# A change to a kernel

A Trainium2 kernel in raw Bass. Each change is traced through the code before it is run; then its result is given, and at the end why.

## The inputs

From the reference program:

~~~python
kernel_name = 'mk_decoder_postln_d1_seqx_r8_4095b5'
~~~

The reference program's inputs, by name, type and shape:

~~~text
x: float32 [64, 128, 128]
ctx_1024: float32 [64, 120, 128]
L0_attn_Wq: float32 [128, 128]
L0_attn_bq: float32 [128]
L0_attn_Wk: float32 [128, 128]
L0_attn_bk: float32 [128]
L0_attn_Wv: float32 [128, 128]
L0_attn_bv: float32 [128]
L0_attn_Wo: float32 [128, 128]
L0_attn_bo: float32 [128]
L0_xattn_ln_m_g: float32 [128]
L0_xattn_ln_m_b: float32 [128]
L0_xattn_ln_l_g: float32 [128]
L0_xattn_ln_l_b: float32 [128]
L0_xattn_Wq: float32 [128, 1024]
L0_xattn_Wkv: float32 [128, 2048]
L0_xattn_Wout: float32 [1024, 128]
L0_ffn_gate_w: float32 [8, 128]
L0_ffn_w_gate: float32 [8, 128, 176]
L0_ffn_w_up: float32 [8, 128, 176]
L0_ffn_w_down: float32 [8, 176, 128]
L0_ffn_sw_gate: float32 [128, 352]
L0_ffn_sw_up: float32 [128, 352]
L0_ffn_sw_down: float32 [352, 128]
~~~

## The kernel

This version passes the check below. Parts that the changes do not touch are left out, as marked.

~~~python
from contextlib import ExitStack
import concourse.bass as bass
from concourse import mybir
F32 = mybir.dt.float32
F32R = mybir.dt.float32r
ALU = mybir.AluOpType
ACT = mybir.ActivationFunctionType
AX = mybir.AxisListType.X
P = 128
EXPERTS = 8
B = 64
S = 128
D = 128
C = 120
H = 16
EPS = 1e-5
def wait(engine, semaphore, count):
    if not isinstance(count, int) or count > 0:
        engine.wait_ge(semaphore, count)
def wait_apart(engine, opened, *waits):
    waits = [(semaphore, count if isinstance(count, int) else engine.to_reg(count)) for semaphore, count in waits]
    engine.wait_ge(opened, 1)
    for semaphore, count in waits:
        wait(engine, semaphore, count)
def pipelined(engine, step, count=B, head=4, tail=4):
# ... lines 26 to 32 left out
def there(s, count=B):
    return not isinstance(s, int) or 0 <= s < count
def landed(s, parity):
    return (s - parity) * 8 + 16
class Room:
    def __init__(self, nc, stack, tag):
        self.nc, self.stack, self.tag = nc, stack, tag
    def sbuf(self, name, shape, dtype=F32):
        return self.stack.enter_context(self.nc.sbuf_tensor(f"{self.tag}_{name}", shape, dtype))
    def psum(self, name, shape):
        return self.stack.enter_context(self.nc.psum_tensor(f"{self.tag}_{name}", shape, F32))
    def sem(self, name):
        return self.stack.enter_context(self.nc.semaphore(f"{self.tag}_{name}"))
def constants(nc, ident, tri):
    with ExitStack() as stack:
        room = Room(nc, stack, "const")
# ... lines 49 to 52 left out
        def _(pool):
            nc.gpsimd.memset(ident[:], 0.0).then_inc(filled, 1)
            nc.gpsimd.memset(tri[:], 1.0).then_inc(filled, 1)
# ... lines 56 to 61 left out
class LaterWeights:
    def __init__(self, nc, stack, gains, w_q, w_kv, w_out, gate_w, w_gate, w_up, w_down, sw_gate, sw_up, sw_down):
        room = Room(nc, stack, "w")
        I = w_q.shape[1]
        F, FS = w_gate.shape[2], sw_gate.shape[1]
        FE = EXPERTS * F
        FA = FE + FS
# ... lines 69 to 75 left out
        self.rows = room.sbuf("rows", [P, 2, FA])
# ... lines 77 to 84 left out
    def load(self, sp):
        gains, w_q, w_kv, w_out, gate_w, w_gate, w_up, w_down, sw_gate, sw_up, sw_down = self.sources
        sp.dma_start(self.wq[:], w_q).then_inc(self.attention_loaded, 16)
        sp.dma_start(self.wkv[:], w_kv).then_inc(self.attention_loaded, 16)
        sp.dma_start(self.wo[:], w_out.rearrange("(j p) d -> p j d", p=P)).then_inc(self.attention_loaded, 16)
        for n, g in enumerate(gains):
            sp.dma_start(self.gain[:, n:n + 1], g.rearrange("(d o) -> d o", o=1)).then_inc(self.gains_loaded, 16)
        sp.dma_start(self.gw_rows[:], gate_w).then_inc(self.gate_loaded, 16)
        for n, (w, sw) in enumerate(((w_gate, sw_gate), (w_up, sw_up))):
            sp.dma_start(self.rows[:, n, 0:self.FE].rearrange("p (e f) -> p e f", f=self.F),
                         w.rearrange("e d f -> d e f")).then_inc(self.mlps_loaded, 16)
            sp.dma_start(self.rows[:, n, self.FE:self.FA], sw).then_inc(self.mlps_loaded, 16)
        full, at = self.FS // P, self.expert_blocks
        sp.dma_start(self.down[:, 0:at, :], w_down.rearrange("e f d -> (e f) d").rearrange("(n p) d -> p n d", p=P)
                     ).then_inc(self.down_loaded, 16)
        sp.dma_start(self.down[:, at:at + full, :], sw_down[0:full * P].rearrange("(n p) d -> p n d", p=P)
# ... lines 101 to 107 stand in the diff
    PAIRS = B // 2
    with ExitStack() as stack:
# ... lines 110 to 125 stand in the diff
        numden = room.sbuf("numden", [P, 2, NE, H])
# ... lines 127 to 167 stand in the diff
        def here(s):
            return there(s, PAIRS)
        def rows_of(dram, s, rows):
            return dram[bass.ds(s * 2, 2), rows, :].rearrange("b s d -> s b d")
        @block.sync
        def _(sp):
# ... lines 174 to 218 stand in the diff
                        k_u = qk[:, 1 - par, u, D:QK].rearrange("p (h d) -> p h d", h=H)
                        v_u = v[:, 1 - par, u].rearrange("p (h e) -> p e h", h=H)
                        nc.gpsimd.tensor_tensor(kv[:, u], k_u.unsqueeze(1).broadcast_to([P, E, H, E]),
                                                v_u.unsqueeze(3).broadcast_to([P, E, H, E]), ALU.mult
                                                ).then_inc(kv_ready, 1)
# ... lines 224 to 284 stand in the diff
                        dve.wait_ge(cum_psum, s2 * 2 + u + 1)
                        q_u = qk[:, par, u, 0:D].rearrange("p (o f) -> p o f", o=1).broadcast_to([P, E, D])
                        nc.vector.tensor_tensor(prod[:, u, 0:E].rearrange("p e h d -> p e (h d)"),
                                                ps_cum[:, u, :].rearrange("p (e f) -> p e f", e=E), q_u, ALU.mult
                                                ).then_inc(cum_taken, 1)
# ... lines 290 to 312 stand in the diff
                    wait(dve, x1_ready, (s3 - 1) * 2)
# ... lines 314 to 357 stand in the diff
            pe.wait_ge(w_loaded, 64)
            for n in range(4):
# ... lines 360 to 365 stand in the diff
                    wait(pe, turned_ready, t)
                if here(t):
                    pe.wait_ge(x_loaded[par], landed(t, par))
                    for u in range(2):
                        last = nc.tensor.transpose(ps_t[:, u * S:(u + 1) * S], x_rows[:, par, u, :], ident[:])
                if here(s3):
                    pe.wait_ge(att_ready, s3 + 1)
                    for u in range(2):
                        last = nc.tensor.transpose(ps_t[:, (2 + u) * S:(3 + u) * S],
                                                   att[:, u].rearrange("p h e -> p (h e)"), ident[:])
                if there(t, STEPS):
# ... lines 377 to 386 stand in the diff
                    pe.wait_ge(sum_ready, s3)
                if here(t):
                    for u in range(2):
                        last = nc.tensor.matmul(ps_vy[:, u * D:(u + 1) * D], turned[:, u, :], w[:, QK:3 * D],
                                                start=True, stop=True)
                if here(s3):
# ... lines 393 to 395 left out
                if there(t, STEPS):
                    last.then_inc(vy_psum, 1)
                if here(s1):
                    pe.wait_ge(qk_ready, s1 + 1)
                    wait(pe, den_taken, s1)
                    nc.tensor.matmul(ps_den[:, 0:2 * D], tri[:], qk[:, 1 - par, :, D:QK], start=True, stop=True
                                     ).then_inc(den_psum, 1)
                    for u in range(2):
                        pe.wait_ge(kv_ready, s1 * 2 + u + 1)
                        wait(pe, cum_taken, s1 * 2 - 1 + u)
                        flat = kv[:, u].rearrange("p e h d -> p (e h d)")
                        for n in range(2):
                            last = nc.tensor.matmul(ps_cum[:, u, n * 512:(n + 1) * 512], tri[:],
                                                    flat[:, n * 512:(n + 1) * 512], start=True, stop=True)
                        last.then_inc(cum_psum, 1)
            pipelined(pe, step, PAIRS, 4, 4)
def split_product(nc, out, stationary, moving, first=True, last=True):
# ... lines 413 to 419 stand in the diff
    KT = K // 2
    PAIRS = H // 2
    UNITS = 2 * PAIRS
    ROUNDS = B // 2
    with ExitStack() as stack:
        room = Room(nc, stack, "x")
# ... lines 426 to 430 left out
        nk = room.sbuf("nk", [KT, 2, 2, 2, D])
# ... lines 432 to 439 left out
        probT = room.sbuf("probT", [KT, 2, 2, 2, S])
        outT = room.sbuf("outT", [P, 2, 2, PAIRS // 2, S])
        hsum = room.sbuf("hsum", [P, 2, D])
        stat = room.sbuf("stat", [P, 2, 6])
# ... lines 444 to 450 stand in the diff
        ps_O = room.psum("ps_O", [P, 2, 512])
        ps_G = room.psum("ps_G", [P, 512])
# ... lines 453 to 459 stand in the diff
        kT_psum, kT_ready = room.sem("kT_psum"), room.sem("kT_ready")
        kT_hi_ready, kT_lo_ready = room.sem("kT_hi_ready"), room.sem("kT_lo_ready")
        G_psum, G_hi_ready, G_lo_ready = room.sem("G_psum"), room.sem("G_hi_ready"), room.sem("G_lo_ready")
# ... lines 463 to 467 left out
        sum_ready, stat_ready, mom_ready = room.sem("sum_ready"), room.sem("stat_ready"), room.sem("mom_ready")
        half_ready, vare_ready, rstd_ready = room.sem("half_ready"), room.sem("vare_ready"), room.sem("rstd_ready")
        xnew_ready, x2_ready = room.sem("xnew_ready"), room.sem("x2_ready")
        block = stack.enter_context(nc.Block())
        def rounds(engine, body):
            with engine.Fori(0, ROUNDS // 2) as i:
                for parity in range(2):
# ... lines 475 to 492 stand in the diff
            pool.wait_ge(half_ready, 1)
            pool.sem_inc(x2_ready, 2)
            def split_keys(n, par):
                wait_apart(pool, half_ready, (kT_ready, n + 1))
                nc.gpsimd.tensor_copy(kT_part[0][:, par], kT_full[:]).then_inc(kT_hi_ready, 1)
# ... lines 498 to 509 stand in the diff
                wait_apart(pool, half_ready, (xnew_ready, n + 1))
# ... lines 511 to 519 stand in the diff
            for k in range(2):
                pool.wait_ge(ones_ready, k + 1)
                nc.gpsimd.affine_select(out=view, in_=view, compare_op=ALU.not_equal, fill=1.0, base=-k * EXPERTS,
                                        pattern=[[-1, EXPERTS], [0, later.F]], channel_multiplier=1
                                        ).then_inc(ones_ready, 1)
            pool.wait_ge(ones_ready, 3)
            nc.gpsimd.tensor_copy(later.spread[:], built).then_inc(spread_ready, 1)
            pool.wait_ge(later.mlps_loaded, 64)
            for n, part in enumerate((later.gate_part, later.up_part)):
                nc.gpsimd.tensor_copy(part[0][:], later.rows[:, n, :]).then_inc(part_ready, 1)
# ... lines 530 to 536 left out
        def _(act):
            for n in range(4):
                act.wait_ge(wT_psum, n + 1)
                dst = (wqT, wkT)[n // 2]
                nc.scalar.copy(dst[:, n % 2 * 4:n % 2 * 4 + 4, :], ps_S[:, n % 2, :]).then_inc(wT_ready, 1)
# ... lines 542 to 545 left out
            act.wait_ge(later.attention_loaded, 48)
            nc.scalar.copy(wv_part[0][:], wkv[:, I:2 * I]).then_inc(wv_hi_ready, 1)
            def G_hi(n, pair):
                act.wait_ge(G_psum, n + 1)
                nc.scalar.copy(G_part[0][:, pair], ps_G[:]).then_inc(G_hi_ready, 1)
            def V_copy(n, hf, u, tile):
                act.wait_ge(V_psum, n + 1)
                nc.scalar.copy(V[:, hf, u, tile, :], ps_V[0:KT, :]).then_inc(V_ready, 1)
            def exponentials(n, k):
                act.wait_ge(max_ready, n + 1)
                for h in range(2):
                    nc.scalar.activation(prob[:, k, h, :], ps_S[:, k, h * K:(h + 1) * K], ACT.Exp,
                                         bias=nmax[:, k, h:h + 1], accum_out=total[:, k, h:h + 1]).then_inc(exp_ready, 1)
            def out_copy(u, hf, n):
                act.wait_ge(O_psum, n + 1)
                nc.scalar.copy(outT[:, u, hf], ps_O[:, u, :]).then_inc(outT_ready, 1)
            def body(r, par):
                unit = r * UNITS
                for s in range(UNITS):
                    act.wait_ge(T_psum, unit + s + 1)
                    nc.scalar.copy(probT[:, s % 2], ps_T[0:KT, s % 2, :]).then_inc(probT_ready, 1)
# ... lines 567 to 585 left out
        def _(dve):
# ... lines 587 to 592 left out
            dve.wait_ge(wv_hi_ready, 1)
            nc.vector.tensor_tensor(wv_part[1][:], wkv[:, I:2 * I], wv_part[0][:].bitcast(F32), ALU.subtract
                                    ).then_inc(wv_lo_ready, 1)
            dve.wait_ge(later.gains_loaded, 64)
            def keys(n):
                dve.wait_ge(kT_psum, n + 1)
                wait(dve, kT_lo_ready, n)
                rows = ps_V[:, 0:2 * K].rearrange("p (u k) -> p u k", u=2)
# ... lines 601 to 606 stand in the diff
                                        G_part[0][:, pair].bitcast(F32).rearrange("p h u q -> p (h u q)"), ALU.subtract
                                        ).then_inc(G_lo_ready, 1)
            def maxima(n, k):
# ... lines 610 to 619 left out
            def residual(r):
                dve.wait_ge(y_psum, r + 1)
                dve.wait_ge(x2_ready, r * 2 + 2)
                nc.vector.tensor_tensor(hsum[:].rearrange("p u d -> p (u d)"), ps_G[:, 0:2 * D],
                                        X[:, bass.ds(r * 2 * D, 2 * D)], ALU.add).then_inc(sum_ready, 1)
                dve.wait_ge(sum_ready, r + 2)
                for u in range(2):
                    nc.vector.bn_stats(stat[:, u, :], hsum[:, u, :]).then_inc(stat_ready, 1)
                for u in range(2):
                    wait_apart(dve, wv_hi_ready, (stat_ready, r * 2 + u + 1))
                    nc.vector.bn_aggr(mom[:, u, :], stat[:, u, :]).then_inc(mom_ready, 1)
            def body(r, par):
                unit = r * UNITS
                for s in range(UNITS):
                    if s:
                        normal(unit + s + 1, (s + 1) % 2)
# ... lines 636 to 646 stand in the diff
            dve.sem_inc(sum_ready, 1)
            for k in range(2):
                maxima(k, k)
# ... lines 650 to 653 left out
        def _(pe):
            pe.wait_ge(later.attention_loaded, 48)
# ... lines 656 to 671 left out
                                            wkT[odd:odd + DH, jj, :], start=True, stop=True)
                last.then_inc(M_psum, 1)
# ... lines 674 to 680 stand in the diff
                        last = nc.tensor.transpose(ps_V[:, at:at + KT], nk[:, par, u, tile, :], ident[0:KT, 0:KT])
                last.then_inc(kT_psum, 1)
            def make_G(pair, keys_par, j):
                for h in range(2):
                    last = split_product(nc, ps_G[:, h * 256:(h + 1) * 256], [m[:, 2 * j + h, :] for m in M_part],
                                         [k[:, keys_par, :, C:K] for k in kT_part])
# ... lines 687 to 700 left out
            def body(r, par):
                unit = r * UNITS
                for s in range(UNITS):
# ... lines 704 to 712 left out
                    if u == 0:
                        pe.wait_ge(G_lo_ready, r * PAIRS + ahead + 1)
# ... lines 715 to 718 left out
                    if u == 0:
                        if s == 0:
                            pe.wait_ge(sum_ready, r + 1)
# ... lines 722 to 743 left out
                pe.wait_ge(G_lo_ready, r * PAIRS + 10)
# ... lines 745 to 763 left out
GROUP = 4
# ... lines 765 to 767 left out
def experts(nc, X, ident, later, out):
    FE, FA = later.FE, later.FA
    NB = later.blocks
    NE = later.expert_blocks
    TOP = -16.0
    ROUTE_AT = 8
    STEPS = 21
# ... lines 775 to 777 left out
    rows_of = [min(P, FA - n * P) for n in range(NB)]
    with ExitStack() as stack:
        room = Room(nc, stack, "e")
# ... lines 781 to 787 left out
        shifted, score, rest, equal, order, first, second, both, picked = (
# ... lines 789 to 791 left out
        c_rows = room.sbuf("c_rows", [P, GROUP, 2 * EXPERTS], F32R)
# ... lines 793 to 799 left out
        stat = room.sbuf("stat", [P, GROUP, 6])
        mom = room.sbuf("mom", [P, GROUP, 2])
        vare = room.sbuf("vare", [P, GROUP])
        rstd = room.sbuf("rstd", [P, GROUP])
        half = room.sbuf("half", [P, GROUP])
# ... lines 805 to 811 left out
        half_ready = room.sem("half_ready")
# ... lines 813 to 822 left out
        sum_ready, stat_ready, mom_ready = room.sem("sum_ready"), room.sem("stat_ready"), room.sem("mom_ready")
        vare_ready, rstd_ready, result_ready = room.sem("vare_ready"), room.sem("rstd_ready"), room.sem("result_ready")
# ... lines 825 to 828 left out
        def here(s):
            return there(s, GROUPS)
# ... lines 831 to 842 left out
        def _(pool):
# ... lines 844 to 848 left out
            def hidden_lo(s, n):
                rows = rows_of[n]
# ... lines 851 to 873 left out
        def _(act):
# ... lines 875 to 881 left out
            def hidden_hi(s, n):
                rows = rows_of[n]
# ... lines 884 to 917 left out
        def _(dve):
# ... lines 919 to 955 left out
            def step(t, par):
                s1, s2 = t - 1, t - 2
                for n in range(NB):
# ... lines 959 to 961 left out
                    if here(s1):
                        rows = rows_of[n]
# ... lines 964 to 967 left out
                        first = act_up if n < NE else hidden
# ... lines 969 to 999 left out
                    if ROUTE_AT <= n and here(t):
                        blocks = NB - ROUTE_AT
                        if n == ROUTE_AT:
                            dve.wait_ge(score_ready, t + 1)
                            wait(dve, c_psum, t)
                        first_k, end_k = ((n + i - ROUTE_AT) * len(routing) // blocks for i in range(2))
                        for k in range(first_k, end_k):
                            back, operation = routing[k]
                            dve.wait_ge(routed, t * STEPS + k + 2 - back)
# ... lines 1009 to 1011 left out
        def _(pe):
            pe.wait_ge(later.gate_loaded, 16)
            nc.tensor.transpose(ps_m[:, 0:EXPERTS], later.gw_rows[:], ident[0:EXPERTS, 0:EXPERTS]).then_inc(gw_psum, 1)
            pe.wait_ge(gw_lo_ready, 1)
            pe.wait_ge(down_lo_ready, 2)
            def project_down(s, n):
                rows = rows_of[n]
# ... lines 1019 to 1023 left out
            def spread_weights(s, n, par):
                pe.wait_ge(cT_ready, s + 1)
                wait(pe, scaled_ready, s * NE + n - 1 if n else s * NE)
                nc.tensor.matmul(ps_c[:, n % 2, :], spread[:, n * P:(n + 1) * P], cT[:, par, :], start=True, stop=True
                                 ).then_inc(spread_psum, 1)
            def step(t, par):
                s1, s2 = t - 1, t - 2
                for n in range(NB):
                    if here(s1):
                        rows = rows_of[n]
                        xT = [x[:, 1 - par, :] for x in xT_part]
                        wait(pe, silu_ready, s1 * NB + n - 1)
# ... lines 1036 to 1039 left out
                        wait(pe, act_ready, s1 * NB + n - 1)
# ... lines 1041 to 1044 left out
                    if n == 0 and here(s1):
                        pe.wait_ge(routed, (s1 + 1) * STEPS)
# ... lines 1047 to 1052 left out
                    if n == LAG and here(s1):
                        wait(pe, yT_ready, s1)
                    if n >= LAG and here(s1):
                        project_down(s1, n - LAG)
                    if n == LAG and here(s2):
                        pe.wait_ge(yT_ready, s2 + 1)
                        wait(pe, lo_ready, s2 + 3 if not isinstance(s2, int) else min(s2 + 3, GROUPS))
# ... lines 1060 to 1062 left out
                    if n == 1 and here(t):
                        pe.wait_ge(x_ready, t + 1)
                        wait(pe, cT_ready, t)
# ... lines 1066 to 1068 left out
                    if n == 4 and here(t):
                        pe.wait_ge(lo_ready, t + 1)
                        wait(pe, sum_ready, t - 1)
                        split_product(nc, ps_m[0:EXPERTS, :], [g[:] for g in gw_part], [x[:, par, :] for x in xT_part]
                                      ).then_inc(logitT_psum, 1)
                    if n == 5 and here(t):
                        wait_apart(pe, down_lo_ready, (logitT_ready, t + 1))
                        for k in range(GROUP):
                            last = nc.tensor.transpose(ps_m[:, k * EXPERTS:(k + 1) * EXPERTS],
                                                       logitT[:, k * S:(k + 1) * S], ident[0:EXPERTS, 0:EXPERTS])
                        last.then_inc(logit_psum, 1)
# ... lines 1080 to 1086 stand in the diff
        tri = stack.enter_context(nc.sbuf_tensor("tri", [P, P], F32))
# ... lines 1088 to 1095 stand in the diff
          "L0_xattn_Wq", "L0_xattn_Wkv", "L0_xattn_Wout", "L0_ffn_gate_w", "L0_ffn_w_gate", "L0_ffn_w_up",
          "L0_ffn_w_down", "L0_ffn_sw_gate", "L0_ffn_sw_up", "L0_ffn_sw_down"]
def kernel(**inputs):
# ... lines 1099 to 1111 left out
~~~

## The check

Each version is built for the chip and then run in the instruction-level simulator with its race detector on. The run must end, and the outputs must be finite and agree with the reference within bounds. A version can fail by a data race, a semaphore race, a deadlock, NaN or inf, wrong values, a read of memory that it has not written, or a refusal by the build. The simulator fills memory that was never written with NaN and refuses most reads of bytes that still belong to an earlier tile.

## Change 1, to the kernel above

~~~diff
--- before.py
+++ after.py
@@ -101,7 +101,7 @@
                      ).then_inc(self.down_loaded, 16)
         sp.dma_start(self.down[0:self.FS - full * P, at + full, :], sw_down[full * P:self.FS]
                      ).then_inc(self.down_loaded, 16)
-def linear_attention(nc, X, nkv, ident, tri, x, ctx, weights, biases, later):
+def linear_attention(nc, X, lat, ident, tri, x, weights, biases, later):
     E = D // H
     NE = E + 1
     QK = 2 * D
@@ -110,16 +110,18 @@
         room = Room(nc, stack, "lin")
         w_rows = room.sbuf("w_rows", [P, 4, D])
         w = room.sbuf("w", [P, 4 * D])
-        b_qkv = room.sbuf("b_qkv", [P, 3 * D])
+        b_qk = room.sbuf("b_qk", [1, QK])
+        b_qk_part = [room.sbuf(f"b_qk_{n}", [1, QK], F32R) for n in ("hi", "lo")]
+        b_v = room.sbuf("b_v", [P, D])
+        ones = room.sbuf("ones", [1, P], F32R)
         b_o = room.sbuf("b_o", [P, D])
         x_rows = room.sbuf("x_rows", [P, 2, 2, D])
-        c_rows = room.sbuf("c_rows", [C, 2, 2, D])
         turned = room.sbuf("turned", [P, 4, S])
-        z = room.sbuf("z", [P, 2, 2, QK])
+        pos = room.sbuf("pos", [P, 2, 2 * QK])
         v = room.sbuf("v", [P, 2, 2, D])
-        mag = room.sbuf("mag", [P, 2, QK])
-        dec = room.sbuf("dec", [P, 2, QK])
-        log = room.sbuf("log", [P, 2, QK])
+        mag = room.sbuf("mag", [P, 2 * QK])
+        dec = room.sbuf("dec", [P, 2 * QK])
+        log = room.sbuf("log", [P, 2 * QK])
         qk = room.sbuf("qk", [P, 2, 2, QK])
         kv = room.sbuf("kv", [P, 2, E, H, E])
         prod = room.sbuf("prod", [P, 2, NE, H, E])
@@ -127,41 +129,37 @@
         inv = room.sbuf("inv", [P, 2, H])
         att = room.sbuf("att", [P, 2, H, E])
         res = room.sbuf("res", [P, 2, 2, D])
-        stat = room.sbuf("stat", [P, 4, 6])
-        mom = room.sbuf("mom", [P, 2, 4, 2])
-        square = room.sbuf("square", [P, 2, 6])
-        scale = room.sbuf("scale", [P, 2, 6])
-        shift = room.sbuf("shift", [P, 2, 6])
-        half = room.sbuf("half", [P, 6])
+        stat = room.sbuf("stat", [P, 2, 6])
+        mom = room.sbuf("mom", [P, 2, 2, 2])
+        square = room.sbuf("square", [P, 2, 4])
+        scale = room.sbuf("scale", [P, 2, 4])
+        shift = room.sbuf("shift", [P, 2, 4])
+        half = room.sbuf("half", [P, 4])
         nlat = room.sbuf("nlat", [P, 2, 2, D])
-        nctx = room.sbuf("nctx", [C, 2, 2, D])
         ps_t = room.psum("ps_t", [P, 512])
         ps_qk = room.psum("ps_qk", [P, 512])
         ps_vy = room.psum("ps_vy", [P, 512])
         ps_cum = room.psum("ps_cum", [P, 2, 1024])
         ps_den = room.psum("ps_den", [P, 512])
-        w_loaded, bqkv_loaded, bo_loaded = room.sem("w_loaded"), room.sem("bqkv_loaded"), room.sem("bo_loaded")
+        w_loaded, bqk_loaded, bvo_loaded = room.sem("w_loaded"), room.sem("bqk_loaded"), room.sem("bvo_loaded")
         res_loaded = [room.sem(f"res_loaded{n}") for n in range(4)]
         x_loaded = [room.sem(f"x_loaded{n}") for n in range(2)]
-        c_loaded = [room.sem(f"c_loaded{n}") for n in range(2)]
         lat_stored = [room.sem(f"lat_stored{n}") for n in range(2)]
-        ctx_stored = [room.sem(f"ctx_stored{n}") for n in range(2)]
         wT_psum, wT_ready = room.sem("wT_psum"), room.sem("wT_ready")
-        half_ready, mom_ready = room.sem("half_ready"), room.sem("mom_ready")
+        half_ready, ones_ready = room.sem("half_ready"), room.sem("ones_ready")
+        b_hi_ready, b_lo_ready = room.sem("b_hi_ready"), room.sem("b_lo_ready")
         t_psum, turned_ready = room.sem("t_psum"), room.sem("turned_ready")
         qk_psum, vy_psum = room.sem("qk_psum"), room.sem("vy_psum")
-        z_ready, v_ready = room.sem("z_ready"), room.sem("v_ready")
+        pos_ready, v_ready, vb_ready = room.sem("pos_ready"), room.sem("v_ready"), room.sem("vb_ready")
         mag_ready, dec_ready, log_ready = room.sem("mag_ready"), room.sem("dec_ready"), room.sem("log_ready")
         qk_ready, kv_ready = room.sem("qk_ready"), room.sem("kv_ready")
         den_psum, cum_psum = room.sem("den_psum"), room.sem("cum_psum")
         den_taken, cum_taken = room.sem("den_taken"), room.sem("cum_taken")
         numden_ready, inv_ready, att_ready = room.sem("numden_ready"), room.sem("inv_ready"), room.sem("att_ready")
         bias_added, sum_ready = room.sem("bias_added"), room.sem("sum_ready")
-        stat_ready = room.sem("stat_ready")
-        cstat_ready = room.sem("cstat_ready")
+        stat_ready, mom_ready = room.sem("stat_ready"), room.sem("mom_ready")
         square_ready, scale_ready, shift_ready = (room.sem(n) for n in ("square_ready", "scale_ready", "shift_ready"))
-        x1_ready, nlat_ready, nctx_ready = room.sem("x1_ready"), room.sem("nlat_ready"), room.sem("nctx_ready")
-        ymom_ready, cmom_ready = room.sem("ymom_ready"), room.sem("cmom_ready")
+        x1_ready, nlat_ready = room.sem("x1_ready"), room.sem("nlat_ready")
         block = stack.enter_context(nc.Block())
         QUART = B // 4
         STEPS = PAIRS + 3
@@ -174,45 +172,41 @@
             for n, weight in enumerate(weights):
                 sp.dma_start(w_rows[:, n, :], weight).then_inc(w_loaded, 16)
             def step(t, par):
-                s2, s5 = t - 2, t - 5
-                if here(s2):
-                    sp.wait_ge(nctx_ready, s2 * 2 + 2)
-                    sp.dma_start(rows_of(nkv, s2, slice(0, C)), nctx[:, par]).then_inc(ctx_stored[par], 16)
+                s5 = t - 5
                 if here(s5):
                     sp.wait_ge(nlat_ready, s5 * 2 + 2)
-                    sp.dma_start(rows_of(nkv, s5, slice(C, C + S)), nlat[:, 1 - par]).then_inc(lat_stored[1 - par], 16)
+                    sp.dma_start(rows_of(lat, s5, slice(0, S)), nlat[:, 1 - par]).then_inc(lat_stored[1 - par], 16)
                 if here(t):
                     wait(sp, t_psum, t - 1)
                     sp.dma_start(x_rows[:, par], rows_of(x, t, slice(0, S))).then_inc(x_loaded[par], 16)
-                    wait(sp, nctx_ready, t * 2 - 2)
-                    sp.dma_start(c_rows[:, par], rows_of(ctx, t, slice(0, C))).then_inc(c_loaded[par], 16)
                 if isinstance(t, int) and t == 5:
                     later.load(sp)
             pipelined(sp, step, PAIRS, 6, 6)
             for par in range(2):
                 sp.wait_ge(lat_stored[par], 16 * PAIRS // 2)
-                sp.wait_ge(ctx_stored[par], 16 * PAIRS // 2)
         @block.gpsimd
         def _(pool):
             nc.gpsimd.memset(half[:], -0.5).then_inc(half_ready, 1)
-            nc.gpsimd.memset(mom[:], 1.0).then_inc(half_ready, 1)
-            pool.wait_ge(half_ready, 2)
-            pool.wait_ge(bo_loaded, 16)
+            nc.gpsimd.memset(ones[:].bitcast(F32), 1.0).then_inc(ones_ready, 1)
+            pool.wait_ge(half_ready, 1)
+            pool.wait_ge(bvo_loaded, 32)
             for n in range(4):
                 pool.wait_ge(res_loaded[n], 16)
             def step(t, par):
-                s1 = t - 1
-                if there(s1, STEPS):
-                    pool.wait_ge(square_ready, s1 * 2 + 2)
-                    wait(pool, shift_ready, s1 * 2 - 2)
-                    wait(pool, x1_ready, (s1 - 4) * 2)
-                    nc.gpsimd.tensor_tensor(scale[:, 1 - par, :], square[:, 1 - par, :], half[:], ALU.pow
+                s1, s4 = t - 1, t - 4
+                if here(s4):
+                    pool.wait_ge(square_ready, s4 * 2 + 2)
+                    wait(pool, x1_ready, s4 * 2 - 2)
+                    nc.gpsimd.tensor_tensor(scale[:, par, :], square[:, par, :], half[:], ALU.pow
                                             ).then_inc(scale_ready, 1)
                 if here(s1):
                     pair = X[:, bass.ds(s1 * 2 * D, 2 * D)]
                     nc.gpsimd.tensor_tensor(pair.rearrange("p (b d) -> p b d", b=2), pair.rearrange("p (b d) -> p b d", b=2),
                                             b_o[:].unsqueeze(1).broadcast_to([P, 2, D]), ALU.add).then_inc(bias_added, 1)
                     pool.wait_ge(v_ready, s1 + 1)
+                    nc.gpsimd.tensor_tensor(v[:, 1 - par], v[:, 1 - par], b_v[:].unsqueeze(1).broadcast_to([P, 2, D]),
+                                            ALU.add).then_inc(vb_ready, 1)
+                    pool.wait_ge(vb_ready, s1 + 1)
                     pool.wait_ge(qk_ready, s1 + 1)
                     for u in range(2):
                         wait(pool, cum_psum, s1 * 2 - 1 + u)
@@ -224,61 +218,59 @@
             pipelined(pool, step, PAIRS, 6, 4)
         @block.scalar
         def _(act):
-            for n in range(3):
-                act.dma_start(b_qkv[:, n * D:(n + 1) * D],
-                              biases[n].rearrange("(o d) -> o d", o=1).broadcast_to([P, D])).then_inc(bqkv_loaded, 16)
-            act.dma_start(b_o[:], biases[3].rearrange("(o d) -> o d", o=1).broadcast_to([P, D])).then_inc(bo_loaded, 16)
+            for n in range(2):
+                act.dma_start(b_qk[:, n * D:(n + 1) * D], biases[n].rearrange("(o d) -> o d", o=1)
+                              ).then_inc(bqk_loaded, 16)
+            for b, n in ((b_v, 2), (b_o, 3)):
+                act.dma_start(b[:], biases[n].rearrange("(o d) -> o d", o=1).broadcast_to([P, D])
+                              ).then_inc(bvo_loaded, 16)
             for n in range(4):
                 act.dma_start(X[:, n * QUART * D:(n + 1) * QUART * D].rearrange("s (b d) -> s b d", d=D),
                               x[n * QUART:(n + 1) * QUART].rearrange("b s d -> s b d")).then_inc(res_loaded[n], 16)
             act.wait_ge(wT_psum, 1)
             nc.scalar.copy(w[:], ps_t[:]).then_inc(wT_ready, 1)
             def step(t, par):
-                s1, s3, s4 = t - 1, t - 3, t - 4
+                s3, s4 = t - 3, t - 4
                 if there(t, STEPS):
                     first, last = (0 if here(t) else 2), (4 if here(s3) else 2)
                     act.wait_ge(t_psum, t + 1)
                     nc.scalar.copy(turned[:, first:last, :], ps_t[:, first * S:last * S]).then_inc(turned_ready, 1)
-                if there(s1, STEPS):
-                    act.wait_ge(shift_ready, s1 * 2 + 2)
                 def normalise(out, rows, column, ready):
-                    height = C if column in (2, 3) else P
-                    nc.scalar.activation(out, rows, ACT.Identity, bias=shift[0:height, 1 - par, column:column + 1],
-                                         scale=scale[0:height, 1 - par, column:column + 1]).then_inc(ready, 1)
-                if here(s1):
-                    wait(act, ctx_stored[1 - par], landed(s1, 1 - par) - 16)
-                    for u in range(2):
-                        normalise(nctx[:, 1 - par, u, :], c_rows[:, 1 - par, u, :], 2 + u, nctx_ready)
+                    nc.scalar.activation(out, rows, ACT.Identity, bias=shift[:, par, column:column + 1],
+                                         scale=scale[:, par, column:column + 1]).then_inc(ready, 1)
                 if here(s4):
+                    act.wait_ge(shift_ready, s4 + 1)
                     wait(act, lat_stored[par], landed(s4, par) - 16)
                     for u in range(2):
-                        normalise(nlat[:, par, u, :], res[:, par, u, :], 4 + u, nlat_ready)
+                        normalise(nlat[:, par, u, :], res[:, par, u, :], 2 + u, nlat_ready)
                     for u in range(2):
                         normalise(X[:, bass.ds((s4 * 2 + u) * D, D)], res[:, par, u, :], u, x1_ready)
                 if here(t):
-                    act.wait_ge(z_ready, t + 1)
+                    act.wait_ge(qk_psum, t + 1)
                     wait(act, dec_ready, t)
-                    nc.scalar.activation(mag[:], z[:, par], ACT.Abs).then_inc(mag_ready, 1)
+                    nc.scalar.activation(mag[:], ps_qk[:], ACT.Abs).then_inc(mag_ready, 1)
+                    wait(act, qk_ready, t - 1)
+                    nc.scalar.activation(pos[:, par], ps_qk[:], ACT.Relu).then_inc(pos_ready, 1)
                     act.wait_ge(mag_ready, t + 1)
                     wait(act, log_ready, t)
                     nc.scalar.activation(dec[:], mag[:], ACT.Exp, scale=-1.0).then_inc(dec_ready, 1)
+                    act.wait_ge(vy_psum, t + 1)
+                    wait(act, sum_ready, s3 + 1)
+                    wait(act, kv_ready, t * 2 - 2)
+                    nc.scalar.copy(v[:, par].rearrange("p u d -> p (u d)"), ps_vy[:, 0:2 * D]).then_inc(v_ready, 1)
                     act.wait_ge(dec_ready, t + 1)
                     wait(act, qk_ready, t)
                     nc.scalar.activation(log[:], dec[:], ACT.Ln, bias=1.0).then_inc(log_ready, 1)
             pipelined(act, step, PAIRS, 4, 4)
         @block.vector
         def _(dve):
-            dve.wait_ge(bqkv_loaded, 48)
-            dve.wait_ge(half_ready, 2)
-            def stats(rows, source, first, ready):
-                for u in range(2):
-                    nc.vector.bn_stats(stat[0:rows, first + u, :], source(u)).then_inc(ready, 1)
-            def moments(rows, par, first, ready, s, done):
-                for u in range(2):
-                    wait_apart(dve, half_ready, (ready, s * 2 + u + 1))
-                    nc.vector.bn_aggr(mom[0:rows, par, first + u, :], stat[0:rows, first + u, :]).then_inc(done, 1)
+            dve.wait_ge(bqk_loaded, 32)
+            nc.vector.tensor_copy(b_qk_part[0][:], b_qk[:]).then_inc(b_hi_ready, 1)
+            dve.wait_ge(b_hi_ready, 1)
+            nc.vector.tensor_tensor(b_qk_part[1][:], b_qk[:], b_qk_part[0][:].bitcast(F32), ALU.subtract
+                                    ).then_inc(b_lo_ready, 1)
             def step(t, par):
-                s1, s2, s3 = t - 1, t - 2, t - 3
+                s1, s2, s3, s4 = t - 1, t - 2, t - 3, t - 4
                 if here(s2):
                     wait(dve, numden_ready, s2)
                     for u in range(2):
@@ -290,23 +282,18 @@
                     nc.vector.tensor_tensor(prod[:, :, E].rearrange("p u h d -> p u (h d)"),
                                             ps_den[:, 0:2 * D].rearrange("p (u f) -> p u f", u=2), qk[:, par, :, 0:D],
                                             ALU.mult).then_inc(den_taken, 1)
-                if there(s1, STEPS):
-                    dve.wait_ge(scale_ready, s1 + 1)
-                    wait(dve, x1_ready, (s1 - 4) * 2)
-                    for columns, rows in ((slice(0, 4), slice(0, 4)), (slice(4, 6), slice(0, 2))):
-                        nc.vector.scalar_tensor_tensor(shift[:, 1 - par, columns], mom[:, 1 - par, rows, 0], -1.0,
-                                                       scale[:, 1 - par, columns], ALU.mult, ALU.mult
-                                                       ).then_inc(shift_ready, 1)
+                if here(s4):
+                    dve.wait_ge(scale_ready, s4 + 1)
+                    wait(dve, x1_ready, s4 * 2 - 2)
+                    nc.vector.scalar_tensor_tensor(shift[:, par, :].rearrange("p (k u) -> p k u", k=2),
+                                                   mom[:, par, :, 0].unsqueeze(1).broadcast_to([P, 2, 2]), -1.0,
+                                                   scale[:, par, :].rearrange("p (k u) -> p k u", k=2), ALU.mult,
+                                                   ALU.mult).then_inc(shift_ready, 1)
                 if here(s1):
                     dve.wait_ge(log_ready, s1 + 1)
                     wait(dve, den_psum, s1 - 1)
-                    nc.vector.scalar_tensor_tensor(qk[:, 1 - par], z[:, 1 - par], 0.0, log[:], ALU.max, ALU.add
-                                                   ).then_inc(qk_ready, 1)
-                if here(t):
-                    dve.wait_ge(qk_psum, t + 1)
-                    nc.vector.tensor_tensor(z[:, par], ps_qk[:].rearrange("p (u f) -> p u f", u=2),
-                                            b_qkv[:, 0:QK].unsqueeze(1).broadcast_to([P, 2, QK]), ALU.add
-                                            ).then_inc(z_ready, 1)
+                    nc.vector.tensor_tensor(qk[:, 1 - par].rearrange("p u f -> p (u f)"), pos[:, 1 - par], log[:], ALU.add
+                                            ).then_inc(qk_ready, 1)
                 if here(s3):
                     dve.wait_ge(vy_psum, t + 1)
                     dve.wait_ge(bias_added, s3 + 1)
@@ -314,44 +301,33 @@
                     nc.vector.tensor_tensor(res[:, 1 - par], ps_vy[:, 2 * D:4 * D].rearrange("p (u f) -> p u f", u=2),
                                             X[:, bass.ds(s3 * 2 * D, 2 * D)].rearrange("p (u f) -> p u f", u=2), ALU.add
                                             ).then_inc(sum_ready, 1)
-                if here(t):
-                    dve.wait_ge(vy_psum, t + 1)
-                    wait(dve, kv_ready, t * 2 - 2)
-                    nc.vector.tensor_tensor(v[:, par], ps_vy[:, 0:2 * D].rearrange("p (u f) -> p u f", u=2),
-                                            b_qkv[:, QK:3 * D].unsqueeze(1).broadcast_to([P, 2, D]), ALU.add
-                                            ).then_inc(v_ready, 1)
                 if here(s3):
-                    wait_apart(dve, half_ready, (sum_ready, s3 + 1), (ymom_ready, s3 * 2))
-                    stats(P, lambda u: res[:, 1 - par, u, :], 0, stat_ready)
+                    wait_apart(dve, b_lo_ready, (sum_ready, s3 + 1), (mom_ready, s3 * 2))
+                    for u in range(2):
+                        nc.vector.bn_stats(stat[:, u, :], res[:, 1 - par, u, :]).then_inc(stat_ready, 1)
                 if here(s2):
                     dve.wait_ge(den_taken, s2 + 1)
                     wait(dve, att_ready, s2)
                     nc.vector.tensor_reduce(numden[:], prod[:], AX, ALU.add).then_inc(numden_ready, 1)
                 if here(s3):
-                    moments(P, par, 0, stat_ready, s3, ymom_ready)
-                if here(t):
-                    wait_apart(dve, half_ready, (c_loaded[par], landed(t, par)), (cmom_ready, t * 2))
-                    stats(C, lambda u: c_rows[:, par, u, :], 2, cstat_ready)
+                    for u in range(2):
+                        wait_apart(dve, b_lo_ready, (stat_ready, s3 * 2 + u + 1))
+                        nc.vector.bn_aggr(mom[:, 1 - par, u, :], stat[:, u, :]).then_inc(mom_ready, 1)
                 if here(s2):
                     dve.wait_ge(numden_ready, s2 + 1)
                     nc.vector.reciprocal(inv[:], numden[:, :, E, :]).then_inc(inv_ready, 1)
-                if here(t):
-                    moments(C, par, 2, cstat_ready, t, cmom_ready)
                 if here(s2):
                     dve.wait_ge(inv_ready, s2 + 1)
                     wait(dve, t_psum, t)
                     nc.vector.tensor_tensor(att[:].rearrange("p u h e -> p u e h"), numden[:, :, 0:E, :],
                                             inv[:].unsqueeze(2).broadcast_to([P, 2, E, H]), ALU.mult
                                             ).then_inc(att_ready, 1)
-                if there(t, STEPS):
-                    if here(s3):
-                        dve.wait_ge(ymom_ready, s3 * 2 + 2)
-                    if here(t):
-                        dve.wait_ge(cmom_ready, t * 2 + 2)
-                    nc.vector.tensor_scalar(square[:, par, 0:4], mom[:, par, :, 1], EPS, None, ALU.add
+                if here(s3):
+                    dve.wait_ge(mom_ready, s3 * 2 + 2)
+                    nc.vector.tensor_scalar(square[:, 1 - par, 0:2], mom[:, 1 - par, :, 1], EPS, None, ALU.add
                                             ).then_inc(square_ready, 1)
-                    nc.vector.tensor_scalar(square[:, par, 4:6], mom[:, par, 0:2, 1], 1.0 + EPS, EPS * EPS, ALU.mult,
-                                            ALU.add).then_inc(square_ready, 1)
+                    nc.vector.tensor_scalar(square[:, 1 - par, 2:4], mom[:, 1 - par, :, 1], 1.0 + EPS, EPS * EPS,
+                                            ALU.mult, ALU.add).then_inc(square_ready, 1)
             pipelined(dve, step, PAIRS, 6, 4)
         @block.tensor
         def _(pe):
@@ -360,6 +336,8 @@
                 last = nc.tensor.transpose(ps_t[:, n * D:(n + 1) * D], w_rows[:, n, :], ident[:])
             last.then_inc(wT_psum, 1)
             pe.wait_ge(wT_ready, 1)
+            pe.wait_ge(b_lo_ready, 1)
+            pe.wait_ge(ones_ready, 1)
             def step(t, par):
                 s1, s3 = t - 1, t - 3
                 if there(t, STEPS):
@@ -377,10 +355,12 @@
                     last.then_inc(t_psum, 1)
                     pe.wait_ge(turned_ready, t + 1)
                 if here(t):
-                    wait(pe, z_ready, t)
+                    wait(pe, pos_ready, t)
                     for u in range(2):
-                        last = nc.tensor.matmul(ps_qk[:, u * QK:(u + 1) * QK], turned[:, u, :], w[:, 0:QK],
-                                                start=True, stop=True)
+                        out = ps_qk[:, u * QK:(u + 1) * QK]
+                        nc.tensor.matmul(out, ones[:], b_qk_part[1][:], start=True, stop=False)
+                        nc.tensor.matmul(out, ones[:], b_qk_part[0][:], start=False, stop=False)
+                        last = nc.tensor.matmul(out, turned[:, u, :], w[:, 0:QK], start=False, stop=True)
                     last.then_inc(qk_psum, 1)
                     wait(pe, v_ready, t)
                 if there(s3 - 1, PAIRS):
@@ -413,7 +393,7 @@
     nc.tensor.matmul(out, stationary[0], moving[1], start=first, stop=False)
     nc.tensor.matmul(out, stationary[1], moving[0], start=False, stop=False)
     return nc.tensor.matmul(out, stationary[0], moving[0], start=False, stop=last)
-def cross_attention(nc, X, nkv, ident, later):
+def cross_attention(nc, X, lat, ctx, ident, later):
     DH = 64
     I = H * DH
     K = C + S
@@ -444,7 +424,11 @@
         mom = room.sbuf("mom", [P, 2, 2])
         vare = room.sbuf("vare", [P, 2])
         rstd = room.sbuf("rstd", [P, 2])
-        half = room.sbuf("half", [P, 1])
+        cstat = room.sbuf("cstat", [C, 2, 6])
+        cmom = room.sbuf("cmom", [C, 2, 2])
+        cvare = room.sbuf("cvare", [C, 2])
+        crstd = room.sbuf("crstd", [C, 2])
+        half = room.sbuf("half", [P, 2])
         xnew = room.sbuf("xnew", [P, 2, D])
         ps_S = room.psum("ps_S", [P, 2, 512])
         ps_T = room.psum("ps_T", [P, 2, 512])
@@ -453,7 +437,10 @@
         ps_V = room.psum("ps_V", [P, 512])
         ones_ready, spread_ready = room.sem("ones_ready"), room.sem("spread_ready")
         part_ready = room.sem("part_ready")
-        nk_loaded = [room.sem(f"nk_loaded{n}") for n in range(2)]
+        ctx_loaded = [room.sem(f"ctx_loaded{n}") for n in range(2)]
+        lat_loaded = [room.sem(f"lat_loaded{n}") for n in range(2)]
+        cstat_ready, cmom_ready, cvare_ready = room.sem("cstat_ready"), room.sem("cmom_ready"), room.sem("cvare_ready")
+        crstd_ready, ctx_ready = room.sem("crstd_ready"), room.sem("ctx_ready")
         wT_psum, wT_ready = room.sem("wT_psum"), room.sem("wT_ready")
         M_psum, M_hi_ready, M_lo_ready = room.sem("M_psum"), room.sem("M_hi_ready"), room.sem("M_lo_ready")
         wv_hi_ready, wv_lo_ready = room.sem("wv_hi_ready"), room.sem("wv_lo_ready")
@@ -475,18 +462,22 @@
                     body(i * 2 + parity, parity)
         @block.sync
         def _(sp):
-            def load(r, b, par):
-                for u in range(2):
-                    sp.dma_start(nk[:, par, u], nkv[bass.ds(b + u, 1)].rearrange("o (t k) d -> k (o t) d", t=2)
-                                 ).then_inc(nk_loaded[par], 16)
-            load(0, 0, 0)
-            load(1, 2, 1)
+            def load(b, par):
+                pair = bass.ds(b, 2)
+                sp.dma_start(nk[0:C, par, :, 0, :], ctx[pair].rearrange("b s d -> s b d")).then_inc(ctx_loaded[par], 16)
+                sp.dma_start(nk[C:KT, par, :, 0, :], lat[pair, 0:KT - C, :].rearrange("b s d -> s b d")
+                             ).then_inc(lat_loaded[par], 16)
+                sp.dma_start(nk[:, par, :, 1, :], lat[pair, KT - C:S, :].rearrange("b s d -> s b d")
+                             ).then_inc(lat_loaded[par], 16)
+            load(0, 0)
+            load(2, 1)
             with sp.Fori(1, ROUNDS // 2) as i:
                 for par in range(2):
                     sp.wait_ge(kT_psum, i * 2 + par - 1)
-                    load(i * 2 + par, i * 4 + par * 2, par)
-            sp.wait_ge(kT_psum, ROUNDS - 1)
-            load(ROUNDS, 0, 0)
+                    load(i * 4 + par * 2, par)
+            for par in range(2):
+                sp.wait_ge(kT_psum, ROUNDS - 1 + par)
+                load(par * 2, par)
         @block.gpsimd
         def _(pool):
             nc.gpsimd.memset(half[:], -0.5).then_inc(half_ready, 1)
@@ -498,12 +489,22 @@
                 pool.wait_ge(kT_hi_ready, n + 1)
                 nc.gpsimd.tensor_tensor(kT_part[1][:, par], kT_full[:], kT_part[0][:, par].bitcast(F32), ALU.subtract
                                         ).then_inc(kT_lo_ready, 1)
+            def normalise_context(n, par):
+                wait_apart(pool, half_ready, (cmom_ready, n * 2 + 2))
+                nc.gpsimd.tensor_scalar(cvare[:], cmom[:, :, 1], EPS, None, ALU.add).then_inc(cvare_ready, 1)
+                pool.wait_ge(cvare_ready, n + 1)
+                nc.gpsimd.tensor_tensor(crstd[:], cvare[:], half[0:C, :], ALU.pow).then_inc(crstd_ready, 1)
+                wait_apart(pool, half_ready, (crstd_ready, n + 1))
+                for u in range(2):
+                    rows = nk[0:C, par, u, 0, :]
+                    nc.gpsimd.tensor_scalar(rows, rows, cmom[:, u, 0:1], crstd[:, u:u + 1], ALU.subtract, ALU.mult
+                                            ).then_inc(ctx_ready, 1)
             def normalise(r, u):
                 n = r * 2 + u
                 wait_apart(pool, half_ready, (mom_ready, n + 1))
                 nc.gpsimd.tensor_scalar(vare[:, u:u + 1], mom[:, u, 1:2], EPS, None, ALU.add).then_inc(vare_ready, 1)
                 pool.wait_ge(vare_ready, n + 1)
-                nc.gpsimd.tensor_tensor(rstd[:, u:u + 1], vare[:, u:u + 1], half[:], ALU.pow).then_inc(rstd_ready, 1)
+                nc.gpsimd.tensor_tensor(rstd[:, u:u + 1], vare[:, u:u + 1], half[:, 0:1], ALU.pow).then_inc(rstd_ready, 1)
                 wait_apart(pool, half_ready, (rstd_ready, n + 1))
                 nc.gpsimd.tensor_scalar(xnew[:, u, :], hsum[:, u, :], mom[:, u, 0:1], rstd[:, u:u + 1], ALU.subtract,
                                         ALU.mult).then_inc(xnew_ready, 1)
@@ -511,9 +512,12 @@
                 nc.gpsimd.tensor_copy(X[:, bass.ds(n * D, D)], xnew[:, u, :]).then_inc(x2_ready, 1)
             def body(r, par):
                 split_keys(r + 1, 1 - par)
+                normalise_context(r + 2, par)
                 normalise(r, 0)
                 normalise(r, 1)
+            normalise_context(0, 0)
             split_keys(0, 0)
+            normalise_context(1, 1)
             built = outT[:].rearrange("p u n j q -> p (u n j q)")[:, 0:later.FE]
             view = built.rearrange("p (e f) -> p e f", f=later.F)
             nc.gpsimd.memset(built, 0.0).then_inc(ones_ready, 1)
@@ -601,6 +605,13 @@
                 nc.vector.tensor_scalar(kT_full[:, :, 0:C], rows[:, :, 0:C], gain[:, 0:1], gain[:, 1:2], ALU.mult, ALU.add)
                 nc.vector.tensor_scalar(kT_full[:, :, C:K], rows[:, :, C:K], gain[:, 2:3], gain[:, 3:4], ALU.mult, ALU.add
                                         ).then_inc(kT_ready, 1)
+            def context_moments(n, par):
+                wait_apart(dve, wv_hi_ready, (ctx_loaded[par], landed(n, par)), (ctx_ready, n * 2))
+                for u in range(2):
+                    nc.vector.bn_stats(cstat[:, u, :], nk[0:C, par, u, 0, :]).then_inc(cstat_ready, 1)
+                for u in range(2):
+                    wait_apart(dve, wv_hi_ready, (cstat_ready, n * 2 + u + 1))
+                    nc.vector.bn_aggr(cmom[:, u, :], cstat[:, u, :]).then_inc(cmom_ready, 1)
             def G_lo(n, pair):
                 dve.wait_ge(G_hi_ready, n + 1)
                 nc.vector.tensor_tensor(G_part[1][:, pair].rearrange("p h u q -> p (h u q)"), ps_G[:],
@@ -636,11 +647,15 @@
                     maxima(unit + s + 2, s % 2)
                     if s == 4:
                         keys(r + 1)
+                    if s == 5:
+                        context_moments(r + 2, par)
                     if s % 2 == 0:
                         G_lo(r * PAIRS + s // 2 + 2, s // 2 % 2)
                 normal(unit + UNITS + 1, 1)
                 residual(r)
+            context_moments(0, 0)
             keys(0)
+            context_moments(1, 1)
             for j in range(2):
                 G_lo(j, j)
             dve.wait_ge(G_lo_ready, 2)
@@ -674,7 +689,8 @@
             pe.wait_ge(M_lo_ready, 4)
             pe.wait_ge(wv_lo_ready, 1)
             def keys(n, par):
-                pe.wait_ge(nk_loaded[par], (n - par) * 16 + 32)
+                pe.wait_ge(ctx_ready, n * 2 + 2)
+                pe.wait_ge(lat_loaded[par], (n - par) * 16 + 32)
                 for u in range(2):
                     for tile in range(2):
                         at = u * K + tile * KT
@@ -1080,7 +1096,7 @@
             run(pe, step)
 def decoder(nc, x, ctx, Wq, bq, Wk, bk, Wv, bv, Wo, bo, m_g, m_b, l_g, l_b, xWq, xWkv, xWout,
             gate_w, w_gate, w_up, w_down, sw_gate, sw_up, sw_down, out):
-    nkv = nc.dram_tensor("normalised_keys", (B, C + S, D), F32, kind="Internal").ap()
+    lat = nc.dram_tensor("latents", (B, S, D), F32, kind="Internal").ap()
     with ExitStack() as stack:
         X = stack.enter_context(nc.sbuf_tensor("X", [P, B * D], F32))
         ident = stack.enter_context(nc.sbuf_tensor("ident", [P, P], F32))
@@ -1088,8 +1104,8 @@
         later = LaterWeights(nc, stack, (m_g, m_b, l_g, l_b), xWq, xWkv, xWout, gate_w, w_gate, w_up, w_down, sw_gate,
                              sw_up, sw_down)
         constants(nc, ident, tri)
-        linear_attention(nc, X, nkv, ident, tri, x, ctx, (Wq, Wk, Wv, Wo), (bq, bk, bv, bo), later)
-        cross_attention(nc, X, nkv, ident, later)
+        linear_attention(nc, X, lat, ident, tri, x, (Wq, Wk, Wv, Wo), (bq, bk, bv, bo), later)
+        cross_attention(nc, X, lat, ctx, ident, later)
         experts(nc, X, ident, later, out)
 INPUTS = ["x", "ctx_1024", "L0_attn_Wq", "L0_attn_bq", "L0_attn_Wk", "L0_attn_bk", "L0_attn_Wv", "L0_attn_bv",
           "L0_attn_Wo", "L0_attn_bo", "L0_xattn_ln_m_g", "L0_xattn_ln_m_b", "L0_xattn_ln_l_g", "L0_xattn_ln_l_b",
~~~

### Trace

1. Hunks, in order.
   - `linear_attention` takes `lat` and loses `ctx`. Context rows, `nctx`, `z` and `b_qkv` leave. `b_qk`, its F32R parts, `ones`, `b_v` and `pos` come in, and statistics narrow to two or four columns.
   - Sync: only latents are stored. Pool: `scale` moves to s4, and `b_v` is added to `v` in place.
   - Scalar: reads `ps_qk` twice (`mag`, `pos`) and copies `ps_vy[:, 0:2*D]` to `v`. Vector: loses the bias adds, `shift` moves to s4, qk is `pos + log`.
   - Tensor: two bias matmuls precede the QK matmul in bank `ps_qk`.
   - `cross_attention`: `cstat`, `cmom`, `cvare`, `crstd`, `half [P, 2]`, and semaphores `ctx_loaded`, `lat_loaded`, `ctx_ready` and others. `nk` comes from `ctx` and `lat`; `context_moments` and `normalise_context` normalise context there. Loads 32 and 33 close the sync stream.
   - `decoder`: DRAM `lat` replaces `nkv`.

2. Bias operands. The DMAs fill `b_qk[1, 256]`; `bqk_loaded` reaches 32. The vector engine writes hi, waits `b_hi_ready`, then writes lo. The PE waits `b_lo_ready` and `ones_ready`. `ones [1, 128]` against `[1, 256]` gives `[128, 256]`. The memset writes the bits of 1.0, exact in any rounding. The Trainium skill does not say whether a build demands another producer form for F32R.

3. Accumulation in `ps_qk`. Unit 0 uses start, accumulate, accumulate on columns 0–255; unit 1 then does the same on 256–511. Unit 1's start clears the whole bank's bits, as the skill's PSUM page states, but unit 0's group is already finished and its data stay. The values are bias plus projection.

4. Is `ps_qk` overwritten too early? At t the PE waits `pos_ready >= t`. `mag` precedes `pos` on the in-order scalar queue, and both have read t-1. `pos[:, par]` waits `qk_ready >= t-1`, the count made by the reader of t-2. `mag`, `dec` and `log` wait respectively for dec, log and qk of t-1. No stale slot.

5. `ps_vy` now has two readers in one bank, ACT and DVE. Within step t, ACT waits `sum_ready >= t-2`, the vector read of that same step. For t=3 that is 1. For t=0..2 there is no vector read. In the loop the PE waits `v_ready >= t`. At t=32 `here(t)` is false, so that wait vanishes, and `att_ready` no longer implies the v read. Does y then collide with the copy of t=31? The PE still waits `turned_ready >= 33`, and that copy follows v of t=31 on the FIFO scalar queue. This closes it.

6. `v[:, par]` waits `kv_ready >= 2t-2`, the two products of t-2. Pool waits `v_ready`, adds `b_v`, waits `vb_ready >= s1+1`, then multiplies. `bvo_loaded >= 32` covers both biases.

7. Late statistics. `square` is made at step s+3 in slot `1-par` and read at s+4 in slot `par`, the same slot. The count `s4*2+2` matches two increments per pair. `scale` and `shift` wait `x1_ready >= s4*2-2`, pair s4-2 finished. Columns 2 and 3 hold var(1+eps)+eps², the composed double norm. Final t is 35 (s4=31) on the pool, vector and scalar streams, given tail 4. Step t's shift needs pool's scale, which needs squares of step t-1; no cycle. `mom` was waited through `mom_ready` a step earlier.

8. Cross shapes. K=248, KT=124. Context fills partitions 0–119 of tile 0, latents 0–3 fill partitions 120–123, latents 4–127 fill tile 1. That matches the old order. `ctx_loaded` gains 16 per load, and `landed(n, par)` gives 16, 32, ... for each slot. `lat_loaded` gains 32, and `(n-par)*16+32` gives 32, 64, .... The sync engine waited for every `lat` store before the block ended.

9. Context order. Moments of n wait `ctx_ready >= 2n`, so `cmom` is free. Pool waits `cmom_ready >= 2n+2`, makes `cvare` and `crstd` with waits, and writes rows in place. PE `keys(n)` waits `ctx_ready >= 2n+2`. `[C, 1]` fp32 scalars on SBUF operands are legal. Prologue: moments 0, normalise 0, PE keys 0, vector keys 0, split 0, moments 1. Body r needs load r+2, released by `kT_psum >= r+1`, already issued from `keys(r)`. No cycle in the printed lines.

10. The end of the ring. Body r=31 asks for `context_moments(33)`, so the last loop issues:
   - par 0: wait `kT_psum >= 31`, load round 32;
   - par 1: wait `kT_psum >= 32`, load round 33 into slot 1.
   
   The three DMAs of load 33 are one on `ctx_loaded[1]` and two on `lat_loaded[1]`. The context one is awaited: landed(33,1)=272. Who awaits the other two? The only wait on `lat_loaded` is in `keys(n)`, and n ends at 32 through `keys(r + 1)`. The last wait on `lat_loaded[1]` is for n=31: 30*16+32=512. The final 544 has no waiter.

11. Does anything else order those two writes? They are issued after the context DMA, and the skill's DMA page says completion is not FIFO per issuing engine. Only a full completion count proves landing, so the context count proves nothing for them. The sync stream ends after the loads. The room's `ExitStack` then releases `nk` (4096 bytes per partition) and its semaphores, and `experts` allocates a fresh room in freed space. An engine barrier does not retire these DMAs of the sync queue. The old stream ended at load 32, which `keys(32)` awaited; the new one leaves 124 rows of tile 1 and four rows of tile 0 in flight by order. Any `experts` buffer over `nk` is written unordered with them. The exact overlap rests on omitted allocations, and what block exit does to outstanding DMAs is not printed. Real timing hides it, but a detector goes by order.

12. Space: the linear room shrinks, and the cross room adds well under 200 bytes per partition. No refusal follows from the printed lines.

13. Weighing. Arithmetic, counts and slot reuse hold. The one open place is load 33: two DMA writes into `nk` that no wait covers before its bytes are handed on. The forecast is a data race between that leftover write and the next phase, tempered by unseen allocation and block-exit behaviour. A semaphore complaint on `lat_loaded` is the lesser alternative.

Verdict before the run: it fails with a data race (chance of passing: 46 in 100).

### Result

The version failed with a data race.

~~~text
RaceCondition: Single-core race (core 0)
WRITE(e_act_up) without proper synchronization with prior op WRITE(x_nk) that updates x_lat_loaded1 to 544, but this WRITE only waited on x_lat_loaded1 >= 512. The prior op is SDMA packets on HWDGE queue of SP (qSPDynamicHW) engines 0,1,2,3 (#184 on engine 0).
Prior Instruction I-1209 :  SP DMACopy out=[dt.float32@x_nk_set+640:[[1024, 124], [256, 2], [1, 128]]] in=[dt.float32@latents_set+33280:[[128, 124], [16384, 2], [1, 128]]] queue=qSPDynamicHW mode=Copy oob_is_err=True cce_op=AluOpType.bypass single_packet=False ant_dge_precooked=True  update:S[x_lat_loaded1]+=16
Current Instruction I-4719 : DVE TensorTensor wait:S[e_up_psum]>=1 out=[dt.float32@e_act_up_set:[[1024, 128], [1, 512]]] in=[dt.float32@e_silu_set:[[1024, 128], [1, 512]], dt.float32@e_ps_up_set:[[1024, 128], [1, 512]]] op=AluOpType.mult  update:S[e_act_ready]++1
~~~

## Trying a fix

Steps 10 and 11 found this: I-1209 is the tile 1 latent DMA of load 33, raising `x_lat_loaded1` to 544; `e_act_up`'s writer I-4719 is covered only to 512. The sync stream must await 544 before block exit, as `linear_attention` awaits `lat_stored`.

~~~diff
--- before.py
+++ after.py
@@ -479,4 +479,6 @@
                 sp.wait_ge(kT_psum, ROUNDS - 1 + par)
                 load(par * 2, par)
+            for par in range(2):
+                sp.wait_ge(lat_loaded[par], (ROUNDS + 2) * 16)
         @block.gpsimd
         def _(pool):
~~~

Each slot receives 17 loads of 32, so (32 + 2) * 16 = 544 is exact and reachable without another engine. Both tiles' DMAs retire before the sync stream leaves the block, while the context count 272 is already awaited by the vector engine. No space is added. The remaining risk is wrong values or a later race in `experts` that this report hid; the printed counts show neither. Chance of passing: 90 in 100.

The patched version passed the check.

The pass confirms the cause and the added wait, in the simulator only; the patched version was not run on a chip. It cures the fault and keeps the whole change. The slot 1 wait does the work; slot 0's likely repeats the one for `keys(32)`, whose tensor call is left out. "reachable without another engine" is false of the count: `load` 33 first waits `kT_psum` >= 32. "must await" is too strong: no printed line reads the latents of round 33, so leaving out the two latent DMAs of load 33 is another possible mend, which was not run.

## Why change 1 failed

The deciding rule comes from the Trainium skill's DMA page: only the full completion count proves that a DMA's data landed, and completion is not FIFO per issuing engine. Before the change, the sync stream's last load was round 32, whose full count `keys(32)` awaited.

On a chip nothing orders the late write either, so stale latents could land in `e_act_up`. Since the load starts about a round earlier, actual harm is doubtful; not run.

The trace in hindsight. The forecast was right, by the right cause. Steps 10 and 11 decided it, and both hold against the message.

Step 11's "Real timing hides it" is a guess that no run shows. It also left the overlap open because allocations are omitted; the message settles that with `e_act_up`. Step 10's "n ends at 32" and step 11's account of `keys(32)` rest on the printed vector call `keys(r + 1)`, as the tensor engine's call is left out. Step 13's lesser alternative, a semaphore complaint, was not reported. Steps 2 to 9 and 12 checked the rest of the change and found no fault in it, and the patched version keeps all that code.

To carry over. When a change lengthens a prefetch ring or splits its completion semaphore, add up each semaphore's final total and find a wait for that full count that comes before the next use of the buffer's bytes, also by a later phase. A wait on a sibling DMA issued earlier on the same queue does not stand in for it.
